# Dense masked graph attention (pre-norm, leaky scores, softmax, residual) with hand-written semaphores and a three-tile software pipeline on five engines

A Trainium2 kernel in raw Bass, reviewed for correctness before it was run.

## The reference

~~~python
import numpy as np
import jax
import jax.numpy as jnp
def _softmax(x, axis=-1):
    return jax.nn.softmax(x, axis=axis)
def _gelu(x):
    return jax.nn.gelu(x, approximate=True)
def _silu(x):
    return jax.nn.silu(x)
def _sigmoid(x):
    return jax.nn.sigmoid(x)
def _layernorm(x, axis=-1, eps=1e-5):
    m = jnp.mean(x, axis=axis, keepdims=True)
    v = jnp.var(x, axis=axis, keepdims=True)
    return (x - m) / jnp.sqrt(v + eps)
def _scatter_add(tgt, idx, src, axis=0):
    return tgt.at[idx].add(src)
def _segment_sum(src, seg, n):
    return jax.ops.segment_sum(src, seg, n)
kernel_name = 'mk_adj_preln_d1_adj_128_309323'
def setup_inputs(seed: int = 0):
    np.random.seed(seed)
    _w = jnp.asarray
    def _rec_inputs():
        import jax
        import jax.numpy as jnp
        _gk = jax.random.key(seed)
        x = -0.000929 + 1 * jax.random.normal(jax.random.fold_in(_gk, 1), (8192, 128), jnp.float32)
        _w = (1.0 + jnp.arange(8192, dtype=jnp.float32)) ** -0.5
        _w = _w / _w.mean()
        _pij = jnp.clip(0.000976562 * _w[:, None] * _w[None, :], 0.0, 1.0)
        _a = jax.random.uniform(jax.random.fold_in(_gk, 2), (8192, 8192)) < _pij
        adj = _a.astype(jnp.int32)
        return x, adj
    x, adj = _rec_inputs()
    def _L0_gnn_setup():
        import jax, jax.numpy as jnp
        import numpy as np
        NEG_BIG = -9000000000000000.0
        LEAKY_SLOPE = 0.2
        key = jax.random.key(seed)
        k1, k2, k3 = jax.random.split(key, 3)
        N, M, D = (8192, 8192, 128)
        qs = jax.random.normal(k1, (N, D), dtype=jnp.float32)
        ks = jax.random.normal(k2, (M, D), dtype=jnp.float32)
        HpGraph_e_k = jax.random.randint(k3, (N, M), 0, 2, dtype=jnp.int32)
        return {'qs': qs, 'ks': ks, 'HpGraph_e_k': HpGraph_e_k}
    _L0_gnn_all = _L0_gnn_setup()
    _L0_gnn_in = {k: v for k, v in _L0_gnn_all.items() if k in ('ks', )}
    del _L0_gnn_all
    return {
        "x": x,
        "adj": adj,
        "L0_gnn_ks": _L0_gnn_in["ks"],
    }
def reference(x, adj, L0_gnn_ks):
    import jax
    import jax.numpy as jnp
    def _L0_gnn_ref(qs, ks, HpGraph_e_k):
        import jax, jax.numpy as jnp
        import numpy as np
        NEG_BIG = -9000000000000000.0
        LEAKY_SLOPE = 0.2
        scores = jnp.einsum('nd,md->nm', qs, ks)
        scores = jax.nn.leaky_relu(scores, negative_slope=LEAKY_SLOPE)
        scores = jnp.where(HpGraph_e_k > 0, scores, NEG_BIG)
        attn = jax.nn.softmax(scores, axis=1)
        return jnp.einsum('nm,md->nd', attn, ks)
    h = jnp.maximum(_layernorm(x, axis=-1), 0.0)
    x = x + _L0_gnn_ref(h, L0_gnn_ks, adj)
    return x
_drawn_inputs = setup_inputs
def setup_inputs(seed=0):
    import zlib
    import numpy as np
    out = dict(_drawn_inputs(seed))
    spreads = {}
    factors = {}
    for name, (base, spread) in spreads.items():
        noise = np.random.default_rng([zlib.crc32(name.encode()), seed]).standard_normal(out[name].shape)
        drawn = base * np.exp(spread * noise) if base else spread * noise
        out[name] = jnp.asarray(drawn.astype(out[name].dtype))
    for name, factor in factors.items():
        out[name] = (out[name] * factor).astype(out[name].dtype)
    return out
~~~

## The kernel

A first version; none has passed the check yet.

The kernel computes `x + softmax(mask(leaky(h ks^T))) ks` for 64 row tiles, with `h` the ReLU of the layer norm of `x`. Keys and their transposes stay in SBUF as fp32r high and low parts, so both matmuls run at the fp32r rate and still approach fp32 accuracy. The adjacency mask enters as a bf16 identity matmul that adds a huge negative number. One step scores tile `i+1`, exponentiates, transposes and multiplies tile `i`, and finishes tile `i-1`; counted semaphores order the engines, and a `Fori` covers the steady state.

~~~python
import concourse.bass as bass
from concourse import mybir
from contextlib import ExitStack
def gat_kernel(nc: bass.Bass, x: bass.AP, adj: bass.AP, ks: bass.AP, out: bass.AP):
    fp32 = mybir.dt.float32
    fp32r = mybir.dt.float32r
    bf16 = mybir.dt.bfloat16
    int32 = mybir.dt.int32
    ALU = mybir.AluOpType
    ACT = mybir.ActivationFunctionType
    AX = mybir.AxisListType
    N, D = x.shape
    M = ks.shape[0]
    P = 128
    TILES = N // P
    CHUNKS = M // P
    BLOCK = 512
    PER_BLOCK = BLOCK // P
    BLOCKS = M // BLOCK
    PAIR = 2 * BLOCK
    PAIRS = M // PAIR
    LOAD = 2 * PAIR
    LOADS = M // LOAD
    STAGED = LOAD // D
    STAGES = CHUNKS // STAGED
    EPS = 1e-5
    SLOPE = 0.2
    NEG_BIG = -9e15
    MASKED = NEG_BIG / SLOPE
    LOWEST = -3e38
    with ExitStack() as ctx:
        def sbuf(name, shape, dtype):
            return ctx.enter_context(nc.sbuf_tensor(name, shape, dtype))
        def psum(name, shape, dtype):
            return ctx.enter_context(nc.psum_tensor(name, shape, dtype))
        def sem(name):
            return ctx.enter_context(nc.semaphore(name))
        keys = sbuf("keys", [P, CHUNKS, 2 * D], fp32r)
        keysT_hi = sbuf("keysT_hi", [P, M], fp32r)
        keysT_lo = sbuf("keysT_lo", [P, M], fp32r)
        ident = sbuf("ident", [P, P], fp32)
        ident_bf = sbuf("ident_bf", [P, P], bf16)
        adj_in = sbuf("adj_in", [P, 2, LOAD], int32)
        mask = sbuf("mask", [P, 2, PAIR], bf16)
        scores = sbuf("scores", [P, M], fp32)
        probs = sbuf("probs", [P, 2, PAIR], fp32)
        probsT_hi = sbuf("probsT_hi", [P, 2, BLOCK], fp32r)
        probsT_lo = sbuf("probsT_lo", [P, 2, BLOCK], fp32r)
        x_in = sbuf("x_in", [P, D], fp32)
        x_norm = sbuf("x_norm", [P, D], fp32)
        hT_hi = sbuf("hT_hi", [P, P], fp32r)
        hT_lo = sbuf("hT_lo", [P, P], fp32r)
        bn = sbuf("bn", [P, 6], fp32)
        mean_var = sbuf("mean_var", [P, 2], fp32)
        var_eps = sbuf("var_eps", [P, 1], fp32)
        rstd = sbuf("rstd", [P, 1], fp32)
        minus_half = sbuf("minus_half", [P, 1], fp32)
        pair_max = sbuf("pair_max", [P, PAIRS], fp32)
        row_max = sbuf("row_max", [P, 1], fp32)
        neg_max = sbuf("neg_max", [P, 1], fp32)
        pair_sum = sbuf("pair_sum", [P, PAIRS], fp32)
        row_sum = sbuf("row_sum", [P, 1], fp32)
        inv_sum = sbuf("inv_sum", [P, 1], fp32)
        x_res = sbuf("x_res", [P, D], fp32)
        out_lo = sbuf("out_lo", [P, D], fp32)
        out_tile = sbuf("out_tile", [P, D], fp32)
        ps_scores = psum("ps_scores", [P, 2, PAIR], fp32)
        ps_T = psum("ps_T", [P, 2, BLOCK], fp32)
        ps_out = psum("ps_out", [P, BLOCK], fp32)
        ps_h = psum("ps_h", [P, BLOCK], fp32)
        adj_loaded = [sem(f"adj_loaded{s}") for s in range(2)]
        keys_loaded = [sem(f"keys_loaded{s}") for s in range(2)]
        x_loaded = sem("x_loaded")
        res_loaded = sem("res_loaded")
        stored = sem("stored")
        zeroed = sem("zeroed")
        consts_ready = sem("consts_ready")
        keys_hi_ready = sem("keys_hi_ready")
        keys_lo_ready = sem("keys_lo_ready")
        keysT_done = sem("keysT_done")
        keysT_hi_ready = sem("keysT_hi_ready")
        keysT_lo_ready = sem("keysT_lo_ready")
        bn_done = sem("bn_done")
        stats_ready = sem("stats_ready")
        eps_added = sem("eps_added")
        rstd_ready = sem("rstd_ready")
        norm_ready = sem("norm_ready")
        hT_done = sem("hT_done")
        hT_hi_ready = sem("hT_hi_ready")
        hT_ready = sem("hT_ready")
        mask_ready = sem("mask_ready")
        scores_done = sem("scores_done")
        relu_ready = sem("relu_ready")
        leaky_ready = sem("leaky_ready")
        max_ready = sem("max_ready")
        neg_max_ready = sem("neg_max_ready")
        probs_ready = sem("probs_ready")
        sum_ready = sem("sum_ready")
        inv_ready = sem("inv_ready")
        T_done = sem("T_done")
        T_hi_ready = sem("T_hi_ready")
        T_lo_ready = sem("T_lo_ready")
        out_done = sem("out_done")
        lo_scaled = sem("lo_scaled")
        out_ready = sem("out_ready")
        ks_chunks = ks.rearrange("(c p) d -> p c d", p=P)
        def staged(s):
            return adj_in[:, s, :].bitcast(fp32).rearrange("p (c d) -> p c d", d=D)
        def rows(i):
            return bass.ds(i * P, P)
        block = ctx.enter_context(nc.Block())
        def steps(engine, step):
            step(-1, scores=True, output=False, tail=False, ahead=True)
            step(0, scores=True, output=True, tail=False, ahead=True)
            with engine.Fori(1, TILES - 2) as i:
                step(i, scores=True, output=True, tail=True, ahead=True)
            step(TILES - 2, scores=True, output=True, tail=True, ahead=False)
            step(TILES - 1, scores=False, output=True, tail=True, ahead=False)
            step(TILES, scores=False, output=False, tail=True, ahead=False)
        @block.sync
        def _(sp):
            def load_x(j, first):
                if not first:
                    sp.wait_ge(norm_ready, j)
                sp.dma_start(x_in[:, :], x[rows(j), :]).then_inc(x_loaded, 16)
            load_x(0, True)
            for s in range(STAGES):
                if s >= 2:
                    sp.wait_ge(keysT_done, (s - 1) * STAGED // PER_BLOCK)
                    sp.wait_ge(keys_lo_ready, s - 1)
                sp.dma_start(staged(s % 2), ks_chunks[:, s * STAGED:(s + 1) * STAGED, :]) \
                    .then_inc(keys_loaded[s % 2], 16)
            def step(i, scores, output, tail, ahead):
                q = i + 1
                first = output is False and scores
                for k in range(LOADS if scores else 0):
                    if first and k < 2:
                        sp.wait_ge(keysT_done, (STAGES - 1 + k) * STAGED // PER_BLOCK)
                        sp.wait_ge(keys_lo_ready, STAGES - 1 + k)
                    else:
                        sp.wait_ge(mask_ready, q * PAIRS + 2 * k - 2)
                    sp.dma_start(adj_in[:, k % 2, :], adj[rows(q), k * LOAD:(k + 1) * LOAD]) \
                        .then_inc(adj_loaded[k % 2], 16)
                    if k == 1 and ahead:
                        load_x(i + 2, False)
                    if k == 2 and tail:
                        finish(i - 1)
                if tail and not scores:
                    finish(i - 1)
            def finish(t):
                sp.wait_ge(out_ready, t + 1)
                sp.dma_start(out[rows(t), :], out_tile[:, :]).then_inc(stored, 16)
                if not isinstance(t, int) or t < TILES - 1:
                    sp.dma_start(x_res[:, :], x[rows(t + 1), :]).then_inc(res_loaded, 16)
            sp.dma_start(x_res[:, :], x[rows(0), :]).then_inc(res_loaded, 16)
            steps(sp, step)
            sp.wait_ge(stored, 16 * TILES)
        @block.gpsimd
        def _(pool):
            nc.gpsimd.memset(ident[:, :], 0.0).then_inc(zeroed, 1)
            nc.gpsimd.memset(ident_bf[:, :], 0.0).then_inc(zeroed, 1)
            nc.gpsimd.memset(minus_half[:, :], -0.5).then_inc(consts_ready, 1)
            pool.wait_ge(zeroed, 2)
            for m in (ident, ident_bf):
                nc.gpsimd.affine_select(out=m[:, :], in_=m[:, :], compare_op=ALU.not_equal, fill=1.0,
                                        base=0, pattern=[[-1, P]], channel_multiplier=1) \
                    .then_inc(consts_ready, 1)
            pool.wait_ge(consts_ready, 3)
            def reciprocal_std(j, first):
                pool.wait_ge(stats_ready, j + 1)
                if not first:
                    pool.wait_ge(norm_ready, j)
                nc.gpsimd.tensor_scalar(var_eps[:, :], mean_var[:, 1:2], EPS, 1.0, ALU.add, ALU.mult) \
                    .then_inc(eps_added, 1)
                pool.wait_ge(eps_added, j + 1)
                nc.gpsimd.tensor_tensor(rstd[:, :], var_eps[:, :], minus_half[:, :], ALU.pow) \
                    .then_inc(rstd_ready, 1)
            reciprocal_std(0, True)
            with pool.Fori(1, TILES) as j:
                reciprocal_std(j, False)
        @block.tensor
        def _(pe):
            pe.wait_ge(consts_ready, 3)
            def transpose_h(j):
                pe.wait_ge(norm_ready, j + 1)
                nc.tensor.transpose(ps_h[:, 0:P], x_norm[:, :], ident[:, :]).then_inc(hT_done, 1)
            transpose_h(0)
            for g in range(BLOCKS):
                s = g * PER_BLOCK // STAGED
                pe.wait_ge(keys_loaded[s % 2], 16 * (s // 2 + 1))
                if g >= 2:
                    pe.wait_ge(keysT_lo_ready, g - 1)
                for k in range(PER_BLOCK):
                    mm = nc.tensor.transpose(ps_T[:, g % 2, k * P:(k + 1) * P],
                                             staged(s % 2)[:, (g * PER_BLOCK + k) % STAGED, :], ident[:, :])
                mm.then_inc(keysT_done, 1)
            pe.wait_ge(keysT_lo_ready, BLOCKS)
            pe.wait_ge(keysT_hi_ready, BLOCKS)
            def score_block(q, p, half, first):
                if half == 0:
                    if p == 0:
                        pe.wait_ge(hT_ready, q + 1)
                    pe.wait_ge(mask_ready, q * PAIRS + p + 1)
                    if not first or p >= 2:
                        pe.wait_ge(leaky_ready, q * PAIRS + p - 1)
                lo, hi = half * BLOCK, (half + 1) * BLOCK
                dst = ps_scores[:, p % 2, lo:hi]
                c = slice(p * PAIR + lo, p * PAIR + hi)
                nc.tensor.matmul(dst, ident_bf[:, :], mask[:, p % 2, lo:hi], start=True, stop=False)
                nc.tensor.matmul(dst, hT_hi[:, :], keysT_hi[:, c], start=False, stop=False)
                nc.tensor.matmul(dst, hT_hi[:, :], keysT_lo[:, c], start=False, stop=False)
                mm = nc.tensor.matmul(dst, hT_lo[:, :], keysT_hi[:, c], start=False, stop=True)
                if half == 1:
                    mm.then_inc(scores_done, 1)
            def transpose_block(i, b, first):
                if b % 2 == 0:
                    pe.wait_ge(probs_ready, i * PAIRS + b // 2 + 1)
                if not first or b >= 2:
                    pe.wait_ge(T_lo_ready, i * BLOCKS + b - 1)
                for k in range(PER_BLOCK):
                    at = (b % 2) * BLOCK + k * P
                    mm = nc.tensor.transpose(ps_T[:, b % 2, k * P:(k + 1) * P],
                                             probs[:, (b // 2) % 2, at:at + P], ident[:, :])
                mm.then_inc(T_done, 1)
            def output_block(i, b, first):
                pe.wait_ge(T_lo_ready, i * BLOCKS + b + 1)
                pe.wait_ge(T_hi_ready, i * BLOCKS + b + 1)
                if b == 0 and not first:
                    pe.wait_ge(out_ready, i)
                for k in range(PER_BLOCK):
                    c = b * PER_BLOCK + k
                    hi_part = probsT_hi[:, b % 2, k * P:(k + 1) * P]
                    lo_part = probsT_lo[:, b % 2, k * P:(k + 1) * P]
                    if c < CHUNKS - 1:
                        nc.tensor.matmul(ps_out[:, 0:2 * D], hi_part, keys[:, c, :], start=(c == 0), stop=False)
                        mm = nc.tensor.matmul(ps_out[:, 0:D], lo_part, keys[:, c, 0:D], start=False, stop=False)
                    else:
                        nc.tensor.matmul(ps_out[:, 0:D], lo_part, keys[:, c, 0:D], start=False, stop=False)
                        mm = nc.tensor.matmul(ps_out[:, 0:2 * D], hi_part, keys[:, c, :], start=False, stop=True)
                mm.then_inc(out_done, 1)
            def step(i, scores, output, tail, ahead):
                q = i + 1
                first_scores = not output and scores
                first_output = output and not tail
                for p in range(PAIRS):
                    for half in range(2):
                        if scores:
                            score_block(q, p, half, first_scores)
                        if p == 0 and tail:
                            output_block(i - 1, BLOCKS - 2 + half, False)
                        if p >= 1 and output:
                            transpose_block(i, 2 * p + half, first_output)
                            output_block(i, 2 * p - 2 + half, first_output)
                    if p == 0 and output:
                        transpose_block(i, 0, first_output)
                        transpose_block(i, 1, first_output)
                    if p == 3 and ahead:
                        transpose_h(i + 2)
            steps(pe, step)
        @block.scalar
        def _(act):
            for s in range(STAGES):
                act.wait_ge(keys_loaded[s % 2], 16 * (s // 2 + 1))
                nc.scalar.copy(keys[:, s * STAGED:(s + 1) * STAGED, 0:D], staged(s % 2)).then_inc(keys_hi_ready, 1)
                for g in range(s * STAGED // PER_BLOCK, (s + 1) * STAGED // PER_BLOCK):
                    act.wait_ge(keysT_done, g + 1)
                    nc.scalar.copy(keysT_hi[:, g * BLOCK:(g + 1) * BLOCK], ps_T[:, g % 2, :]) \
                        .then_inc(keysT_hi_ready, 1)
            def relu(q, p, first):
                act.wait_ge(scores_done, q * PAIRS + p + 1)
                if not first:
                    act.wait_ge(probs_ready, (q - 1) * PAIRS + p + 1)
                nc.scalar.activation(scores_sb(p), ps_scores[:, p % 2, :], ACT.Relu, scale=1.0 / SLOPE - 1.0) \
                    .then_inc(relu_ready, 1)
            def exponentials(i, p, first):
                if p == 0:
                    act.wait_ge(neg_max_ready, i + 1)
                if not first or p >= 2:
                    act.wait_ge(T_done, i * BLOCKS + 2 * p - 2)
                nc.scalar.activation(probs[:, p % 2, :], scores_sb(p), ACT.Exp, bias=neg_max[:, :], scale=1.0,
                                     accum_out=pair_sum[:, p:p + 1]).then_inc(probs_ready, 1)
            def hi_part(i, b, first):
                act.wait_ge(T_done, i * BLOCKS + b + 1)
                if not first or b >= 2:
                    act.wait_ge(out_done, i * BLOCKS + b - 1)
                nc.scalar.copy(probsT_hi[:, b % 2, :], ps_T[:, b % 2, :]).then_inc(T_hi_ready, 1)
            def scores_sb(p):
                return scores_tile[:, p * PAIR:(p + 1) * PAIR]
            scores_tile = scores
            def step(i, scores, output, tail, ahead):
                q = i + 1
                first_scores = not output and scores
                first_output = output and not tail
                for p in range(PAIRS):
                    if output:
                        if p == 0:
                            exponentials(i, 0, first_output)
                        else:
                            hi_part(i, 2 * p, first_output)
                        if p + 1 < PAIRS:
                            exponentials(i, p + 1, first_output)
                    if scores:
                        relu(q, p, first_scores)
                    if output:
                        if p == 0:
                            hi_part(i, 0, first_output)
                        hi_part(i, 2 * p + 1, first_output)
            steps(act, step)
        @block.vector
        def _(dve):
            def statistics(j, first):
                dve.wait_ge(x_loaded, 16 * j + 16)
                nc.vector.bn_stats(bn[:, :], x_in[:, :]).then_inc(bn_done, 1)
                dve.wait_ge(bn_done, j + 1)
                if not first:
                    dve.wait_ge(rstd_ready, j)
                nc.vector.bn_aggr(mean_var[:, :], bn[:, :]).then_inc(stats_ready, 1)
            def normalise(j, first):
                dve.wait_ge(rstd_ready, j + 1)
                if not first:
                    dve.wait_ge(hT_done, j)
                nc.vector.tensor_scalar(x_norm[:, :], x_in[:, :], mean_var[:, 0:1], rstd[:, 0:1],
                                        ALU.subtract, ALU.mult).then_inc(norm_ready, 1)
            def split_h(j):
                dve.wait_ge(hT_done, j + 1)
                nc.vector.tensor_scalar(hT_hi[:, :], ps_h[:, 0:P], 0.0, None, ALU.max).then_inc(hT_hi_ready, 1)
                dve.wait_ge(hT_hi_ready, j + 1)
                nc.vector.scalar_tensor_tensor(out=hT_lo[:, :], in0=ps_h[:, 0:P], scalar=0.0,
                                               in1=hT_hi[:, :].bitcast(fp32), op0=ALU.max, op1=ALU.subtract) \
                    .then_inc(hT_ready, 1)
            def make_mask(q, p, first):
                k = p // 2
                dve.wait_ge(adj_loaded[k % 2], (q * (LOADS // 2) + k // 2 + 1) * 16)
                if not first or p >= 2:
                    dve.wait_ge(scores_done, q * PAIRS + p - 1)
                nc.vector.tensor_scalar(mask[:, p % 2, :], adj_in[:, k % 2, (p % 2) * PAIR:(p % 2 + 1) * PAIR],
                                        0.0, MASKED, ALU.is_le, ALU.mult).then_inc(mask_ready, 1)
            def leaky(q, p):
                dve.wait_ge(relu_ready, q * PAIRS + p + 1)
                s = scores_tile[:, p * PAIR:(p + 1) * PAIR]
                nc.vector.tensor_tensor_reduce(out=s, in0=ps_scores[:, p % 2, :], in1=s, scale=SLOPE, scalar=LOWEST,
                                               op0=ALU.add, op1=ALU.max, accum_out=pair_max[:, p:p + 1]) \
                    .then_inc(leaky_ready, 1)
            def lo_part(i, b):
                dve.wait_ge(T_hi_ready, i * BLOCKS + b + 1)
                nc.vector.tensor_tensor(probsT_lo[:, b % 2, :], ps_T[:, b % 2, :],
                                        probsT_hi[:, b % 2, :].bitcast(fp32), ALU.subtract) \
                    .then_inc(T_lo_ready, 1)
            def maximum(q):
                dve.wait_ge(leaky_ready, (q + 1) * PAIRS)
                nc.vector.tensor_reduce(row_max[:, :], pair_max[:, :], axis=AX.X, op=ALU.max).then_inc(max_ready, 1)
                dve.wait_ge(max_ready, q + 1)
                nc.vector.tensor_scalar(neg_max[:, :], row_max[:, :], -1.0, None, ALU.mult) \
                    .then_inc(neg_max_ready, 1)
            def inverse_sum(i):
                dve.wait_ge(probs_ready, (i + 1) * PAIRS)
                nc.vector.tensor_reduce(row_sum[:, :], pair_sum[:, :], axis=AX.X, op=ALU.add).then_inc(sum_ready, 1)
                dve.wait_ge(sum_ready, i + 1)
                nc.vector.reciprocal(inv_sum[:, :], row_sum[:, :]).then_inc(inv_ready, 1)
            def finish(t, first):
                dve.wait_ge(out_done, (t + 1) * BLOCKS)
                dve.wait_ge(res_loaded, 16 * t + 16)
                dve.wait_ge(inv_ready, t + 1)
                nc.vector.scalar_tensor_tensor(out=out_lo[:, :], in0=ps_out[:, D:2 * D], scalar=inv_sum[:, 0:1],
                                               in1=x_res[:, :], op0=ALU.mult, op1=ALU.add).then_inc(lo_scaled, 1)
                dve.wait_ge(lo_scaled, t + 1)
                if not first:
                    dve.wait_ge(stored, 16 * t)
                nc.vector.scalar_tensor_tensor(out=out_tile[:, :], in0=ps_out[:, 0:D], scalar=inv_sum[:, 0:1],
                                               in1=out_lo[:, :], op0=ALU.mult, op1=ALU.add).then_inc(out_ready, 1)
            scores_tile = scores
            dve.wait_ge(consts_ready, 3)
            statistics(0, True)
            normalise(0, True)
            split_h(0)
            for s in range(STAGES):
                dve.wait_ge(keys_hi_ready, s + 1)
                c = slice(s * STAGED, (s + 1) * STAGED)
                nc.vector.tensor_tensor(keys[:, c, D:2 * D], staged(s % 2), keys[:, c, 0:D].bitcast(fp32),
                                        ALU.subtract).then_inc(keys_lo_ready, 1)
                for g in range(s * STAGED // PER_BLOCK, (s + 1) * STAGED // PER_BLOCK):
                    dve.wait_ge(keysT_hi_ready, g + 1)
                    c = slice(g * BLOCK, (g + 1) * BLOCK)
                    nc.vector.tensor_tensor(keysT_lo[:, c], ps_T[:, g % 2, :], keysT_hi[:, c].bitcast(fp32),
                                            ALU.subtract).then_inc(keysT_lo_ready, 1)
            make_mask(0, 0, True)
            def step(i, scores, output, tail, ahead):
                q = i + 1
                first_scores = not output and scores
                for p in range(PAIRS):
                    if output and p >= 1:
                        lo_part(i, 2 * p)
                    if scores and p + 1 < PAIRS:
                        make_mask(q, p + 1, first_scores)
                    if p == PAIRS - 1 and ahead or p == PAIRS - 1 and scores and not isinstance(i, int):
                        make_mask(q + 1, 0, False)
                    if p == 1 and ahead:
                        statistics(i + 2, False)
                    if p == 2 and ahead:
                        normalise(i + 2, False)
                    if p == 0 and tail:
                        finish(i - 1, isinstance(i, int) and i == 1)
                    if p == PAIRS - 1 and ahead:
                        dve.wait_ge(scores_done, (q + 1) * PAIRS)
                        split_h(i + 2)
                    if scores:
                        leaky(q, p)
                    if p == PAIRS - 1:
                        if output:
                            inverse_sum(i)
                        if scores:
                            maximum(q)
                    if output and p == 0:
                        lo_part(i, 0)
                    if output:
                        lo_part(i, 2 * p + 1)
            steps(dve, step)
_INS = ["x", "adj", "L0_gnn_ks"]
def kernel(**inputs):
    import numpy as _np
    import concourse.bacc as _bacc
    from concourse import mybir as _mybir
    from concourse.bass_utils import run_bass_kernel_spmd as _run
    nc = _bacc.Bacc("TRN2", target_bir_lowering=False, num_devices=1)
    arrays, args = {}, []
    for name in _INS:
        a = _np.ascontiguousarray(inputs[name])
        arrays[f"in_{name}_dram"] = a
        args.append(nc.dram_tensor(f"in_{name}_dram", a.shape, _mybir.dt.from_np(a.dtype), kind="ExternalInput").ap())
    shape = inputs["x"].shape
    args.append(nc.dram_tensor("out_dram", shape, _mybir.dt.float32, kind="ExternalOutput").ap())
    gat_kernel(nc, *args)
    r = _run(nc, [arrays], core_ids=[0])
    return r.results[0]["out_dram"]
~~~

## The check

The check is the build for the chip, then a run in the instruction-level simulator with its race detector on. The run must end, and the outputs must be finite and agree with the reference within bounds. The ways it can end:

A. it passes
B. a data race: two accesses to the same memory (SBUF, PSUM or DRAM) that nothing orders, a PSUM bank conflict among them
C. a semaphore race: a wait that different increments can meet, or an increment or clear that is not ordered with a wait and can change what the wait sees
D. deadlock or hang: instructions wait on each other for ever, whether the build finds the cycle, the simulator stops, or the run times out
E. NaN or inf turns up in an output or on the way
F. wrong values: finite, but they differ from the reference by more than the check allows
G. a read of memory that was never written or still holds another tile's data, or an access out of bounds
H. the build refuses the kernel: no space, an operand or instruction that the hardware rules do not allow, or a check of the builder such as low-precision accumulation
I. the chip stops the program with an error

## The review, before the run

**Space.** The large SBUF tensors take 205,056 bytes per partition (`keys` 65,536, two `keysT` and `scores` 32,768 each, `adj_in` 16,384, and so on). The small ones add a few hundred. That is under the 208 KiB which the Trainium skill's SBUF page gives as usable. PSUM is 4 + 2 + 1 + 1 = 8 banks, exactly full, and no matmul output crosses a bank.

**Key staging.** `adj_in` doubles as the staging buffer. A slot is refilled after `keysT_done` 4 or 8 and `keys_lo_ready` 1 or 2. The first adjacency loads wait for 12/3 and 16/4. `keys_lo` waits for `keys_hi`, so the ScalarE reader is covered as well. Each slot has its own DMA semaphore with one load in flight.

**Adjacency and mask.** Load k of tile q reuses the slot of pairs 2k-4 and 2k-3, and the wait is `q * PAIRS + 2 * k - 2`. At k=0 this is `8q-2`, pair 5 of the previous tile, which is right. `adj_loaded` rises by 32 per tile and slot, as `(q * (LOADS // 2) + k // 2 + 1) * 16` expects. Mask slots wait for `scores_done` of pair p-2.

**ps_scores.** PE waits for `leaky_ready` at `8q+p-1`, which means pair p-2 has been read. `leaky` follows `relu`, so ScalarE and VectorE never read one bank together.

**ps_T and probsT.** Transpose b waits for `T_lo_ready` at `16i+b-1`. `hi_part` waits for `out_done` at `16i+b-1`. `lo_part` gets that order through `T_hi_ready`. `probs` waits for `T_done` at `16i+2p-2`.

**ps_out.** `output_block(i, 0)` waits for `out_ready >= i`. Only c=0 has `start=True`, and it covers columns 0:2D, so the narrower accumulations find their bits set.

**ps_h and hT.** `transpose_h(i+2)` has no direct wait for the reader of `ps_h`. PE has already passed `hT_ready >= q+1` for tile i+1 in the same step. `split_h(i+2)` waits for all eight `scores_done` of tile i+1.

**Same-engine hazards.**
- `neg_max` is rewritten after `inverse_sum(i)` has seen all eight `probs_ready`.
- `pair_sum` is rewritten only after the next `neg_max_ready`, which follows its reduction.
- `out_lo` is protected through `res_loaded`, whose DMA waits for `out_ready`.
- `inv_sum` is protected through `out_ready`, `out_done` and `T_hi_ready`.
- `bn`, `mean_var`, `var_eps` and `rstd` are chained through `rstd_ready` and `norm_ready`.

**Deadlock.** The tightest place is VectorE at p=7, which waits for `scores_done` at `8(q+1)` before `leaky(q, 7)`. PE needs only mask 7, leaky 5, lo 12 and exp 7 for that last score, and all were issued at p=6 or earlier. `lo_part(i, 14)` needs `hi_part` 14, hence `output_block` 12, which precedes the second score half on PE. SP's `finish(i-1)` between loads 2 and 3 needs only VectorE's p=0 work.

**Edges.** Steps -1, 0, 1..61, 62, 63 and 64 give 64 scores, outputs and stores. `make_mask(64, 0)` is never issued. `finish(0)` in the loop waits for `stored >= 0`. The final wait is 16*64.

**Numerics.** Relu at scale 4, then add and scale 0.2, gives the leaky slope. At 4.5e16 an fp32 ulp is about 4e9, so scores vanish in masked entries. A row with no edge (about 2% of the last rows) therefore becomes uniform, as in the reference. Masked exponentials in other rows are 0. The dropped low-by-low product is negligible.

**Least trust.** Operand legality and instruction semantics deserve the least trust: `nc.gpsimd.tensor_tensor(..., ALU.pow)` on the Pool engine, and `tensor_tensor_reduce`. The latter must apply `scale` before its max reduction, otherwise `pair_max` is five times too large. Register-valued waits inside `Fori` come next. Nothing in the code contradicts these uses.

Chances: A 66%, B 6%, C 3%, D 3%, E 2%, F 5%, G 2%, H 12%, I 1%.
Forecast: A.

## The result

The version passed the check.

## Why

The one run shown passed with the race detector on. No earlier try and no run with a part left out is shown, so every "would have broken" below is reasoning from the code and was not run.

**Score banks.** A pair slot of `ps_scores` is two banks, and each half fills one. ScalarE reads a slot after `scores_done`. VectorE reads it only after `relu_ready`. PE reuses it after `pe.wait_ge(leaky_ready, q * PAIRS + p - 1)`, a count that includes pair p-2 and no later one. Releasing PE on `relu_ready` instead would let a matmul write a bank that `leaky` still reads.

**Transpose banks.** `ps_T` goes from PE to ScalarE to VectorE and back to PE, through `T_done`, `T_hi_ready` and `T_lo_ready`. The key prologue uses the same two banks. `pe.wait_ge(keysT_lo_ready, BLOCKS)` closes it before the first tile.

**Output bank.** `output_block(i, 0)` waits for `out_ready >= i`, so `finish(i - 1)` has read `ps_out`. The only `start=True` is the matmul for c=0 over all 2D columns. Under the accumulate rule in the Trainium skill's "PSUM — Partial Sum Buffer", every later matmul then adds, including those over columns 0:D. A second `start=True` on the first low-part matmul would overwrite the first high-part sum in columns 0:D.

**hT.** The pair `hT_hi`, `hT_lo` has one copy. `dve.wait_ge(scores_done, (q + 1) * PAIRS)` holds `split_h(i + 2)` until the current tile's last score matmul is done. That wait stands before `leaky(q, 7)` in VectorE's code, so it could close a cycle. It does not: the last score pair needs `leaky_ready` at `8q+6`, which is pairs 0 to 5, and `mask_ready` at `8q+8`, whose last mask is made at p=6. The transpose and the output block placed before the second half at p=7 need low parts up to 12 (a count of `16i+13`), and low part 12 comes at p=6. `lo_part(i, 14)`, also in front of the wait, needs `hi_part` 14 and so `output_block` 12, which stands before the second half on PE. `make_mask(q + 1, 0)` in front of the wait needs scores through pair 6 and an adjacency load that itself waits for masks through pair 5.

**Adjacency slots.** Load k waits for `mask_ready` at `8q + 2k - 2`, so both masks from the slot's former content exist. The staging use of the same memory ends with `keysT_done` 12 and 16 and `keys_lo_ready` 3 and 4. One load per slot is in flight, so 16 more on its semaphore means that this load has landed.

**Small tensors.** `inverse_sum(i)` waits for all eight `probs_ready` before `maximum(q)` writes `neg_max`. The next tile's exponentials wait for `neg_max_ready`, so `pair_sum` is not rewritten under its reduction.

**Numbers.** `leaky` forms `s + 4 * relu(s)` and scales by 0.2. A masked score becomes about -9e15, equal across a row. The last rows expect about four edges each, so nearly two in a hundred have none. There the maximum must also be about -9e15. If the reduction used values before the scale, the exponent would be about +3.6e16 and `Exp` would give inf. At these odds a row without an edge is all but certain among 8192, so the finite pass shows that the simulator applies `scale` before the reduction.

**Operands.** The build accepted `ALU.pow` on Pool, the fp32r operands and the loop-valued waits.

**Not settled.** The outputs' margin against the bounds is not shown. Nor is it shown how fp32r is rounded in the simulator, or whether the low parts are needed for the check.

## On a chip

The pass does not show chip timing, how the chip rounds fp32r, or what Pool's `ALU.pow` returns there; nothing shown covers the last two. The Trainium skill's "ScalarE: Activation LUTs" measures `exp` on trn2 off by up to 165 ULP, and whether the simulator models that error is not shown.

## The review in hindsight

The review forecast A and was right. The deciding step was to work the tightest wait with numbers: "PE needs only mask 7, leaky 5, lo 12 and exp 7 for that last score, and all were issued at p=6 or earlier." With the slot counts for `ps_scores`, `ps_T`, `probs` and `adj_in`, that settled most of the race and deadlock cases by lines of code.

Two gaps are real, though neither changed the outcome. On `tensor_tensor_reduce` it said a late scale would make `pair_max` "five times too large" and stopped there. Carried to the rows without an edge, which it had itself counted, the slip ends in inf, so that risk belonged partly under E. It also did not name the handover of `ps_T` from the key prologue to the first tile, which `pe.wait_ge(keysT_lo_ready, BLOCKS)` orders.

Its 12% on H rested on operand legality that the pages do not decide. The build settled it.

## What to carry to other kernels

In a kernel with counted semaphores, turn each wait into the index of the last operation it includes, and compare that with the last user of the slot, also at the change of tile and at the handover from a prologue. Where an engine waits early in its step for another engine's last operation, list what that operation needs, and check that whatever the waiter supplies to it, directly or through other engines, stands earlier in the waiter's code. For accumulation groups of unequal width open at once in one bank × quadrant, where a single matmul has `start=True`, check that it is the first one issued there. Carry numeric doubts to the extreme rows, such as a fully masked one.
